# Raw-semaphore graph attention with residual layer norm: resident adjacency, looped column blocks of scores, and a transposed tail

A Trainium2 kernel in raw Bass, reviewed for correctness before it was run.

## The reference

~~~python
import numpy as np
import jax
import jax.numpy as jnp
def _softmax(x, axis=-1):
    return jax.nn.softmax(x, axis=axis)
def _gelu(x):
    return jax.nn.gelu(x, approximate=True)
def _silu(x):
    return jax.nn.silu(x)
def _sigmoid(x):
    return jax.nn.sigmoid(x)
def _layernorm(x, axis=-1, eps=1e-05):
    m = jnp.mean(x, axis=axis, keepdims=True)
    v = jnp.var(x, axis=axis, keepdims=True)
    return (x - m) / jnp.sqrt(v + eps)
def _scatter_add(tgt, idx, src, axis=0):
    return tgt.at[idx].add(src)
def _segment_sum(src, seg, n):
    return jax.ops.segment_sum(src, seg, n)
kernel_name = 'mk_adj_resnorm_d1_adj_r2_5f6a17'
def setup_inputs(seed: int=0):
    np.random.seed(seed)
    _w = jnp.asarray
    def _rec_inputs():
        import jax
        import jax.numpy as jnp
        _gk = jax.random.key(seed)
        x = -9.806e-05 + 1 * jax.random.normal(jax.random.fold_in(_gk, 1), (2048, 128), jnp.float32)
        _a = jax.random.bernoulli(jax.random.fold_in(_gk, 2), 0.00195312, (2048, 2048))
        _a = jnp.logical_or(_a, jnp.swapaxes(_a, -1, -2))
        _a = jnp.logical_or(_a, jnp.eye(2048, dtype=bool))
        _af = _a.astype(jnp.float32)
        _af = _af * jax.random.uniform(jax.random.fold_in(_gk, 3), (2048, 2048), jnp.float32, 0.05, 1)
        adj = _af
        return (x, adj)
    x, adj = _rec_inputs()
    def _L0_gnn_setup():
        import jax, jax.numpy as jnp
        import numpy as np
        N_NODE = 2048
        N_FEA_IN = 128
        N_FEA_OUT = 128
        key = jax.random.key(seed)
        k_x, k_a, k_w, k_att = jax.random.split(key, 4)
        stdv_w = 1.0 / np.sqrt(N_FEA_OUT)
        stdv_a = 1.0 / np.sqrt(2 * N_FEA_OUT)
        X = jax.random.normal(k_x, (N_NODE, N_FEA_IN), dtype=jnp.float32)
        A = jax.random.uniform(k_a, (N_NODE, N_NODE), dtype=jnp.float32)
        W = jax.random.uniform(k_w, (N_FEA_IN, N_FEA_OUT), minval=-stdv_w, maxval=stdv_w, dtype=jnp.float32)
        a = jax.random.uniform(k_att, (1, 2 * N_FEA_OUT), minval=-stdv_a, maxval=stdv_a, dtype=jnp.float32)
        return {'X': X, 'A': A, 'W': W, 'a': a}
    _L0_gnn_all = _L0_gnn_setup()
    _L0_gnn_in = {k: v for k, v in _L0_gnn_all.items() if k in ('W', 'a')}
    del _L0_gnn_all
    return {'x': x, 'adj': adj, 'L0_gnn_W': _L0_gnn_in['W'], 'L0_gnn_a': _L0_gnn_in['a']}
def reference(x, adj, L0_gnn_W, L0_gnn_a):
    import jax
    import jax.numpy as jnp
    def _L0_gnn_ref(X, A, W, a):
        import jax, jax.numpy as jnp
        import numpy as np
        N_NODE = 2048
        N_FEA_IN = 128
        N_FEA_OUT = 128
        XW = jnp.matmul(X, W)
        f = W.shape[1]
        s_col = jnp.matmul(XW, a[0, :f])
        s_row = jnp.matmul(XW, a[0, f:])
        Z1 = jax.nn.leaky_relu(s_row[:, None] + s_col[None, :], negative_slope=0.01)
        den = jnp.exp(Z1)
        num = jnp.matmul(A, den)
        att = jnp.where(num != 0, den / jnp.where(num != 0, num, 1.0), 0.0)
        H = jnp.matmul(A, jnp.matmul(att, XW))
        return H
    x = _layernorm(x + _L0_gnn_ref(x, adj, L0_gnn_W, L0_gnn_a), axis=-1)
    return x
_drawn_inputs = setup_inputs
def setup_inputs(seed=0):
    import zlib
    import numpy as np
    out = dict(_drawn_inputs(seed))
    spreads = {}
    factors = {}
    for name, (base, spread) in spreads.items():
        noise = np.random.default_rng([zlib.crc32(name.encode()), seed]).standard_normal(out[name].shape)
        drawn = base * np.exp(spread * noise) if base else spread * noise
        out[name] = jnp.asarray(drawn.astype(out[name].dtype))
    for name, factor in factors.items():
        out[name] = (out[name] * factor).astype(out[name].dtype)
    return out
~~~

## The kernel

A first version; none has passed the check yet.

The kernel keeps the whole transposed adjacency in SBUF and walks the 16 column blocks of the attention matrix, so the 2048 by 2048 score matrix is never stored. For each block it forms `den`, multiplies it by the adjacency into PSUM, divides to get a transposed attention tile, and accumulates its product with `xw` in four PSUM banks. TensorE runs one chunk ahead of the VectorE division, with two copies of `den`, `att`, `dn` and `xwp`. The tail transposes that product, applies the adjacency again, transposes back, and finishes the residual layer norm in buffers that are free by then.

~~~python
import concourse.bass as bass
from concourse import mybir
from contextlib import ExitStack
P = 128
W = 512
FEAT = 128
def graph_attention_layernorm(nc, xT, x, adjT, w, a2, out):
    F32 = mybir.dt.float32
    ALU = mybir.AluOpType
    ACT = mybir.ActivationFunctionType
    N = x.shape[0]
    NB = N // P
    NC = N // W
    NP2 = NB // 2
    SLOPE = 0.01
    EPS = 1e-5
    ctx = ExitStack()
    with ctx:
        def sb(name, shape):
            return ctx.enter_context(nc.sbuf_tensor(name, shape, F32))
        def sem(name):
            return ctx.enter_context(nc.semaphore(name))
        AT = sb("AT", [P, NB, N])
        den0 = sb("den0", [P, NB, P])
        den1 = sb("den1", [P, NB, P])
        den = [den0, den1]
        rrow = sb("rrow", [P, N])
        crow = sb("crow", [P, N])
        xw = sb("xw", [P, NB, FEAT])
        xTs = sb("xTs", [P, N])
        att = sb("att", [P, 2, W])
        zt = sb("zt", [P, W])
        dn = sb("dn", [P, 2, W])
        safe = sb("safe", [P, W])
        xwp = sb("xwp", [P, 2, FEAT])
        ws = sb("ws", [P, FEAT])
        a2s = sb("a2s", [P, 2])
        acs = sb("acs", [P, 2, P])
        ones = sb("ones", [P, P])
        ident = sb("ident", [P, P])
        rc = sb("rc", [P, NB, 2])
        epst = sb("epst", [P, 1])
        stats = sb("stats", [P, NB, 6])
        mv = sb("mv", [P, NB, 2])
        rstd = sb("rstd", [P, NB])
        xwT = den1[:, :, :].rearrange("p b j -> p (b j)")
        BT = xTs
        B = den0
        HT = crow
        xs = den1
        y = xw
        ps = ctx.enter_context(nc.psum_tensor("ps", [P, 8, W], F32))
        num = [ps[:, c, :] for c in range(NC)]
        bt = [ps[:, NC + c, :] for c in range(NC)]
        s_in = sem("inputs_loaded")
        s_at = sem("adj_loaded")
        s_x = sem("x_loaded")
        s_pool = sem("constants_set")
        s_acs = sem("a_spread")
        s_p0 = sem("setup_products")
        s_e0 = sem("setup_evicted")
        s_lz = sem("den_exponent_ready")
        s_xwp = sem("xwp_ready")
        s_den = sem("den_ready")
        s_num = sem("num_ready")
        s_dz = sem("att_exponent_ready")
        s_dn = sem("att_den_ready")
        s_att = sem("att_ready")
        s_bt = sem("bt_added")
        s_v = sem("vector_steps")
        s_bts = sem("bt_evicted")
        s_tb = sem("b_transposed")
        s_bs = sem("b_evicted")
        s_ht = sem("ht_ready")
        s_hts = sem("ht_evicted")
        s_th = sem("h_transposed")
        s_var = sem("variances_ready")
        s_std = sem("std_ready")
        s_y = sem("y_ready")
        s_out = sem("stored")
        block = ctx.enter_context(nc.Block())
        PER_CHUNK = 5
        PER_BLOCK = NC * PER_CHUNK + 1
        def before(J, c):
            return J * PER_BLOCK + 1 + c * PER_CHUNK + (c > 0)
        def masked(J, c):
            return before(J, c) + PER_CHUNK
        @block.sync
        def _(sp):
            sp.dma_start(xTs[:, :], xT).then_inc(s_in, 16)
            sp.dma_start(ws[:, :], w).then_inc(s_in, 16)
            sp.dma_start(a2s[:, :], a2).then_inc(s_in, 16)
            for b in range(NB):
                sp.dma_start(AT[:, b, :], adjT[b * P:(b + 1) * P, :]).then_inc(s_at, 16)
            sp.wait_ge(s_num, NB * NC)
            sp.dma_start(xs[:, :, :], x.rearrange("(b p) f -> p b f", p=P)).then_inc(s_x, 16)
            for h in range(2):
                sp.wait_ge(s_y, h + 1)
                sp.dma_start(out.rearrange("(b p) f -> p b f", p=P)[:, h * 8:(h + 1) * 8, :],
                             y[:, h * 8:(h + 1) * 8, :]).then_inc(s_out, 16)
            sp.wait_ge(s_out, 32)
        @block.gpsimd
        def _(pool):
            nc.gpsimd.memset(ones[:, :], 1.0).then_inc(s_pool, 1)
            nc.gpsimd.memset(epst[:, :], EPS).then_inc(s_pool, 1)
            pool.wait_ge(s_pool, 2)
            nc.gpsimd.affine_select(out=ident[:, :], in_=ones[:, :], compare_op=ALU.is_equal, fill=0.0, base=0,
                                    pattern=[[-1, P]], channel_multiplier=1).then_inc(s_pool, 1)
        @block.tensor
        def _(pe):
            pe.wait_ge(s_in, 48)
            for c in range(NC):
                mm = nc.tensor.matmul(num[c], ws[:, :], xTs[:, c * W:(c + 1) * W], start=True, stop=True)
            mm.then_inc(s_p0, 1)
            for b in range(NB):
                mm = nc.tensor.matmul(bt[b // 4][:, (b % 4) * P:(b % 4 + 1) * P], xTs[:, b * P:(b + 1) * P], ws[:, :],
                                      start=True, stop=True)
            mm.then_inc(s_p0, 1)
            pe.wait_ge(s_e0, 1)
            pe.wait_ge(s_acs, 2)
            for c in range(NC):
                mm = nc.tensor.matmul(num[c], acs[:, 1, :], xwT[:, c * W:(c + 1) * W], start=True, stop=True)
            mm.then_inc(s_p0, 1)
            pe.wait_ge(s_e0, 2)
            for c in range(NC):
                mm = nc.tensor.matmul(bt[c], acs[:, 0, :], xwT[:, c * W:(c + 1) * W], start=True, stop=True)
            mm.then_inc(s_p0, 1)
            pe.wait_ge(s_e0, 3)
            for b in range(NB):
                mm = nc.tensor.matmul(num[0][:, 2 * b:2 * b + 2], xwT[:, b * P:(b + 1) * P], a2s[:, :],
                                      start=True, stop=True)
            mm.then_inc(s_p0, 1)
            pe.wait_ge(s_e0, 5)
            pe.wait_ge(s_at, 16 * NB)
            def add_bt(J, pu, c, t, first, last):
                if c == 0:
                    pe.wait_ge(s_xwp, J + 1)
                pe.wait_ge(s_att, t + 1)
                nc.tensor.matmul(bt[c], xwp[:, pu, :], att[:, c % 2, :],
                                 start=first, stop=last).then_inc(s_bt, 1)
            def pair(J0, first, last):
                for u in range(2):
                    pe.wait_ge(s_den, J0 + u + 1)
                    for c in range(NC):
                        t = (J0 + u) * NC + c
                        if not (first and u == 0):
                            pe.wait_ge(s_v, masked(J0 + u - 1, c))
                        for k in range(NB):
                            mm = nc.tensor.matmul(num[c], den[u][:, k, :], AT[:, k, c * W:(c + 1) * W],
                                                  start=(k == 0), stop=(k == NB - 1))
                        mm.then_inc(s_num, 1)
                        if not (first and u == 0 and c == 0):
                            pu, pc = (u, c - 1) if c else (u - 1, NC - 1)
                            add_bt(J0 + pu, pu % 2, pc, t - 1, first and pu == 0, last and pu == 1)
            pair(0, True, False)
            with pe.Fori(1, NP2 - 1) as p:
                pair(2 * p, False, False)
            pair(NB - 2, False, True)
            add_bt(NB - 1, 1, NC - 1, NB * NC - 1, False, True)
            pe.wait_ge(s_pool, 3)
            pe.wait_ge(s_bts, 1)
            for b in range(NB):
                mm = nc.tensor.transpose(num[b // 4][:, (b % 4) * P:(b % 4 + 1) * P], BT[:, b * P:(b + 1) * P], ident[:, :])
            mm.then_inc(s_tb, 1)
            pe.wait_ge(s_bs, 1)
            for c in range(NC):
                for k in range(NB):
                    mm = nc.tensor.matmul(bt[c], B[:, k, :], AT[:, k, c * W:(c + 1) * W], start=(k == 0), stop=(k == NB - 1))
                mm.then_inc(s_ht, 1)
            for c in range(NC):
                pe.wait_ge(s_hts, c + 1)
                for b in range(4 * c, 4 * c + 4):
                    mm = nc.tensor.transpose(num[c][:, (b % 4) * P:(b % 4 + 1) * P], HT[:, b * P:(b + 1) * P], ident[:, :])
                mm.then_inc(s_th, 1)
        @block.scalar
        def _(act):
            act.wait_ge(s_p0, 1)
            nc.scalar.activation(xwT[:, :], ps[:, 0:4, :].rearrange("p c w -> p (c w)"), ACT.Identity).then_inc(s_e0, 1)
            act.wait_ge(s_p0, 2)
            act.wait_ge(s_e0, 1)
            nc.scalar.activation(xw[:, :, :].rearrange("p b f -> p (b f)"),
                                 ps[:, 4:8, :].rearrange("p c w -> p (c w)"), ACT.Identity).then_inc(s_e0, 1)
            def exps(J, u, first=False):
                if not first:
                    act.wait_ge(s_bt, (J - 1) * NC)
                nc.scalar.copy(xwp[:, u, :], xw[:, bass.ds(J, 1), :]).then_inc(s_xwp, 1)
                act.wait_ge(s_lz, J + 1)
                nc.scalar.activation(den[u][:, :, :], den[u][:, :, :], ACT.Exp).then_inc(s_den, 1)
            act.wait_ge(s_e0, 2)
            exps(0, 0, True)
            def pair(J0, first, last):
                for u in range(2):
                    for c in range(NC):
                        t = (J0 + u) * NC + c
                        act.wait_ge(s_dz, t + 1)
                        nc.scalar.activation(dn[:, c % 2, :], dn[:, c % 2, :], ACT.Exp).then_inc(s_dn, 1)
                        if c == 0 and not (last and u == 1):
                            exps(J0 + u + 1, 1 - u, first and u == 0)
            pair(0, True, False)
            with act.Fori(1, NP2 - 1) as p:
                pair(2 * p, False, False)
            pair(NB - 2, False, True)
            act.wait_ge(s_bt, NB * NC)
            nc.scalar.activation(BT[:, :], ps[:, 4:8, :].rearrange("p c w -> p (c w)"), ACT.Identity).then_inc(s_bts, 1)
            act.wait_ge(s_tb, 1)
            nc.scalar.activation(B[:, :, :].rearrange("p b f -> p (b f)"),
                                 ps[:, 0:4, :].rearrange("p c w -> p (c w)"), ACT.Identity).then_inc(s_bs, 1)
            for c in range(NC):
                act.wait_ge(s_ht, c + 1)
                nc.scalar.activation(HT[:, c * W:(c + 1) * W], bt[c], ACT.Identity).then_inc(s_hts, 1)
            act.wait_ge(s_var, 1)
            nc.scalar.activation(rstd[:, :], mv[:, :, 1], ACT.Sqrt, bias=epst[:, :]).then_inc(s_std, 1)
        @block.vector
        def _(dve):
            dve.wait_ge(s_pool, 2)
            dve.wait_ge(s_in, 48)
            for h in range(2):
                nc.vector.tensor_scalar(acs[:, h, :], ones[:, :], a2s[:, h:h + 1], None, ALU.mult).then_inc(s_acs, 1)
            dve.wait_ge(s_e0, 2)
            dve.wait_ge(s_p0, 3)
            nc.vector.tensor_copy(rrow[:, :], ps[:, 0:4, :].rearrange("p c w -> p (c w)")).then_inc(s_e0, 1)
            dve.wait_ge(s_p0, 4)
            nc.vector.tensor_copy(crow[:, :], ps[:, 4:8, :].rearrange("p c w -> p (c w)")).then_inc(s_e0, 1)
            dve.wait_ge(s_p0, 5)
            nc.vector.tensor_copy(rc[:, :, :].rearrange("p b t -> p (b t)"), ps[:, 0, 0:2 * NB]).then_inc(s_e0, 1)
            dve.wait_ge(s_e0, 5)
            def exponent(J, u, v):
                flat = den[u][:, :, :].rearrange("p b j -> p (b j)")
                for k in range(NB):
                    i = nc.vector.tensor_scalar(den[u][:, k, :], crow[:, bass.ds(J * P, P)], rc[:, k, 1:2], None, ALU.add)
                i.then_inc(s_v, 1)
                dve.wait_ge(s_v, v + 1)
                nc.vector.scalar_tensor_tensor(flat, flat, SLOPE, flat, ALU.mult, ALU.max).then_inc(s_lz, 1)
            exponent(0, 0, 0)
            def pair(J0, first, last):
                for u in range(2):
                    J = J0 + u
                    for c in range(NC):
                        t = J * NC + c
                        q = c % 2
                        cs = slice(c * W, (c + 1) * W)
                        v = before(J, c) - (last and u == 1 and c > 0)
                        nc.vector.tensor_scalar(zt[:, :], rrow[:, cs], rc[:, bass.ds(J, 1), 0], None, ALU.add).then_inc(s_v, 1)
                        dve.wait_ge(s_v, v + 1)
                        if not (first and u == 0 and c == 0):
                            dve.wait_ge(s_att, t)
                        nc.vector.scalar_tensor_tensor(dn[:, q, :], zt[:, :], SLOPE, zt[:, :],
                                                       ALU.mult, ALU.max).then_inc(s_dz, 1)
                        dve.wait_ge(s_dz, t + 1)
                        dve.wait_ge(s_num, t + 1)
                        nc.vector.tensor_scalar(zt[:, :], num[c], 0.0, None, ALU.is_equal).then_inc(s_v, 1)
                        dve.wait_ge(s_v, v + 2)
                        nc.vector.tensor_tensor(safe[:, :], zt[:, :], num[c], ALU.add).then_inc(s_v, 1)
                        dve.wait_ge(s_v, v + 3)
                        nc.vector.reciprocal(safe[:, :], safe[:, :]).then_inc(s_v, 1)
                        dve.wait_ge(s_dn, t + 1)
                        nc.vector.scalar_tensor_tensor(dn[:, q, :], num[c], 0.0, dn[:, q, :],
                                                       ALU.not_equal, ALU.mult).then_inc(s_v, 1)
                        dve.wait_ge(s_v, v + 5)
                        if not (first and u == 0 and c < 2):
                            dve.wait_ge(s_bt, t - 1)
                        nc.vector.tensor_tensor(att[:, q, :], dn[:, q, :], safe[:, :], ALU.mult).then_inc(s_att, 1)
                        if c == 0 and not (last and u == 1):
                            exponent(J + 1, 1 - u, v + PER_CHUNK)
            pair(0, True, False)
            with dve.Fori(1, NP2 - 1) as p:
                pair(2 * p, False, False)
            pair(NB - 2, False, True)
            dve.wait_ge(s_x, 16)
            v = 1 + NB * PER_BLOCK - 1
            for c in range(NC):
                dve.wait_ge(s_th, c + 1)
                for b in range(4 * c, 4 * c + 4):
                    nc.vector.tensor_tensor(y[:, b, :], xs[:, b, :], num[c][:, (b % 4) * P:(b % 4 + 1) * P],
                                            ALU.add).then_inc(s_v, 1)
                    v += 1
                    dve.wait_ge(s_v, v)
                    nc.vector.bn_stats(stats[:, b, :], y[:, b, :]).then_inc(s_v, 1)
                    v += 1
                    dve.wait_ge(s_v, v)
                    i = nc.vector.bn_aggr(mv[:, b, :], stats[:, b, :])
            i.then_inc(s_var, 1)
            dve.wait_ge(s_std, 1)
            nc.vector.reciprocal(rstd[:, :], rstd[:, :]).then_inc(s_v, 1)
            dve.wait_ge(s_v, v + 1)
            for b in range(NB):
                i = nc.vector.tensor_scalar(y[:, b, :], y[:, b, :], mv[:, b, 0:1], rstd[:, b:b + 1],
                                            ALU.subtract, ALU.mult)
                if b % 8 == 7:
                    i.then_inc(s_y, 1)
def kernel(x, adj, L0_gnn_W, L0_gnn_a):
    import numpy as np
    import concourse.bacc as bacc
    from concourse import mybir
    from concourse.bass_utils import run_bass_kernel_spmd
    a = np.asarray(L0_gnn_a)
    x = np.asarray(x)
    arrays = {
        "xT": np.ascontiguousarray(x.T),
        "x": np.ascontiguousarray(x),
        "adjT": np.ascontiguousarray(np.asarray(adj).T),
        "w": np.ascontiguousarray(L0_gnn_W),
        "a2": np.ascontiguousarray(a.reshape(2, FEAT).T),
    }
    nc = bacc.Bacc("TRN2", target_bir_lowering=False, num_devices=1)
    args = [nc.dram_tensor(n, v.shape, mybir.dt.from_np(v.dtype), kind="ExternalInput").ap() for n, v in arrays.items()]
    args.append(nc.dram_tensor("out", x.shape, mybir.dt.float32, kind="ExternalOutput").ap())
    graph_attention_layernorm(nc, *args)
    r = run_bass_kernel_spmd(nc, [arrays], core_ids=[0])
    return r.results[0]["out"]
~~~

## The check

The check is the build for the chip, then a run in the instruction-level simulator with its race detector on. The run must end, and the outputs must be finite and agree with the reference within bounds. The ways it can end:

A. it passes
B. a data race: two accesses to the same memory (SBUF, PSUM or DRAM) that nothing orders, a PSUM bank conflict among them
C. a semaphore race: a wait that different increments can meet, or an increment or clear that is not ordered with a wait and can change what the wait sees
D. deadlock or hang: instructions wait on each other for ever, whether the build finds the cycle, the simulator stops, or the run times out
E. NaN or inf turns up in an output or on the way
F. wrong values: finite, but they differ from the reference by more than the check allows
G. a read of memory that was never written or still holds another tile's data, or an access out of bounds
H. the build refuses the kernel: no space, an operand or instruction that the hardware rules do not allow, or a check of the builder such as low-precision accumulation
I. the chip stops the program with an error

## The review, before the run

**Space.** `AT` takes 128 KiB per partition. Six 8 KiB buffers add 48 KiB, the chunk buffers 12 KiB and the rest about 4 KiB, so the total is just over 192 KiB. The Trainium skill (SBUF — State Buffer) gives about 208 KiB usable, so it fits. `ps` takes all eight banks: `num` is 0–3 and `bt` is 4–7.

**Algebra.** `matmul(num[c], den[u][:, k, :], AT[:, k, ...])` gives num transposed, [j, i]. `rrow` plus `rc[:, J, 0]` is s_row[i] + s_col[j] in the same layout. `crow` plus `rc[:, k, 1:2]` is the [k, j] layout needed for the stationary side. `max(0.01*z, z)` is the leaky ReLU. The tail's two transposes and its product with `AT` give H in row layout.

**Count of `s_v`.** `exponent(0, 0, 0)` adds 1, each chunk adds 5, and each block but the last adds one more exponent.
- `before(0,0)`=1, `before(0,1)`=7 and `before(1,0)`=22 all match the program order.
- For J=15 and c>0 the subtracted 1 accounts for the missing exponent.
- The total is 1+16·20+15 = 336, the tail's starting `v`.
- PE's `masked(J0 + u - 1, c)` only names blocks up to 14, so it needs no correction.

**`num` banks.** DVE's last read is the `not_equal` step, the fifth increment of the chunk, and PE waits for exactly that value before reusing bank c. Before the tail transposes, PE has passed `s_att` ≥ 64.

**`bt` banks.** `start` is true only for J=0 in each bank and `stop` only for J=15. No other group uses those banks while they accumulate.

**Double buffers.**
- `att[q]` waits for `s_bt` ≥ t−1, the add of chunk t−2.
- `dn[q]` and `safe` are covered by `dve.wait_ge(s_att, t)`.
- `xwp[u]` waits for `(J - 1) * NC`, all four adds of block J−2.
- `den[1-u]` is rewritten after `s_num` ≥ 4J+1, so every product of block J−1 has finished.
- `zt` is rewritten only after the waits on its readers.

**Aliases.** `xwT` in `den1` is dead once `s_p0` reaches 5. The load of `xs` waits for `s_num` ≥ 64. `HT` in `crow` follows `s_lz` ≥ 16 on ScalarE. `y` in `xw` follows the last `xwp` copy through PE. ScalarE never waits on `s_pool` for `epst`, but `s_var` carries that order from DVE.

**Deadlock.** PE's order is mm(t), add(t−1), mm(t+1). ScalarE's exps(J+1) needs add(J−1,3), which follows mm(J,0). That product needs only `s_den` ≥ J+1, already posted. DVE's exponent(J+1) comes after att(J,0), which needs nothing from the blocked exps. No cycle exists.

**Semaphores.** ScalarE and DVE both increment `s_e0`, but DVE first waits for 2, so the values are ordered. Waits on DMA semaphores shared by several transfers (48, 256, 32) need every transfer.

**Packed banks.** Several starting products share a bank in the setup and the transposes. The Trainium skill (PSUM — Partial Sum Buffer) says a start clears bits and not data, and none of these groups accumulates across products.

**Numerics.** Everything is fp32. Exponents stay small and the diagonal keeps num positive. Variance is biased, with eps added before the square root. Every element of `stats`, `mv`, `att` and `xwp` is written before it is read.

**Least trusted place.** The builder's acceptance of the loop-indexed operands is the open question. `nc.scalar.copy(xwp[:, u, :], xw[:, bass.ds(J, 1), :])` has a [128,128] output and a [128,1,128] input, which a strict shape check would refuse. `rc[:, bass.ds(J, 1), 0]` is a pointer scalar at a register-held offset. The many waits with computed values also need registers. No line shown settles these, though each names the right bytes and stays in range: the loop reaches J+1 = 14 at most.

Chances: A 0.64, B 0.06, C 0.03, D 0.04, E 0.01, F 0.04, G 0.02, H 0.14, I 0.02.

Forecast: A

## The result

The version passed the check.

## Why

The pass rests on counts that agree on every trip and on reuse of each buffer only after its last reader. The lines below show how; none of the slips named was run.

**The `s_v` count.** Each chunk adds five, and each block but the last adds one more in `exponent`. At block 15, `before(15, 0)` is 316, and chunk 0 ends at 321 with no exponent after it. The formula gives `before(15, 1)` = 322, so `v = before(J, c) - (last and u == 1 and c > 0)` brings it back to 321. Without that correction, chunk 1's first write would bring the semaphore to 322 while VectorE waited for 323, its own later increment, and it would hang. The total is 336, which the tail's `v = 1 + NB * PER_BLOCK - 1` matches.

**`num` reuse.** Three VectorE instructions read `num[c]`, and the last is the `ALU.not_equal` step, the chunk's fifth increment. `pe.wait_ge(s_v, masked(J0 + u - 1, c))` waits for that fifth. A `masked` smaller by one would no longer name that read, but the bank would still be covered: before mm(t) TensorE has passed add(t−2), whose wait for `s_att` ≥ t−1 already follows chunk t−4's `not_equal`.

**`bt` accumulation.** Block 0's add for chunk 3 is issued with u = 1, because adds trail by one chunk. The flag is `first and pu == 0`, which still covers it. Had it tested `u`, that add would have had no start, and on a chip it would have added onto the s_col values the setup left in the bank.

**`xwp` and `den`.** `act.wait_ge(s_bt, (J - 1) * NC)` covers all four adds of block J−2, the last reader of `xwp[u]`. `dve.wait_ge(s_num, t + 1)` at c = 0 precedes `exponent(J + 1, 1 - u, ...)`, so TensorE has finished block J−1's products on the copy being rewritten.

**Progress.** TensorE issues mm(J,0), then add(J−1,3). ScalarE runs the exponential of chunk (J,0), then `exps` for J+1, which waits for that add. The matmul waits for `s_den` ≥ J+1 and for the mask of (J−1,0), both reached earlier. The add waits for att(J−1,3), whose ScalarE exponential also came earlier. So ScalarE waits on TensorE, and nothing TensorE still needs lies behind that wait.

**Aliases.** `sp.wait_ge(s_num, NB * NC)` keeps the load of `xs` out of `den1` until the last product has read it. An earlier load could have overwritten live `den` values.

**Numerics.** The adjacency's diagonal is at least 0.05 and `den` is positive, so `num` is never zero. The spread of z is about a third, so the exponentials stay of order one.

**What is not settled.** There is no run with a wait removed, so no wait is shown to be necessary. The zero-mask path is never taken with these inputs. The size of the error against the reference is not shown.

## On a chip

A simulator pass does not show how ScalarE's fitted Exp and Sqrt round on silicon; the Trainium skill (ScalarE: Activation LUTs) reports errors up to 165 and 58 units in the last place over [1,2), small beside a normalised output, but the check's bound is not shown. Timing, and the accuracy of fp32 matmuls on the device, are not run and rest on nothing shown.

## The review in hindsight

The forecast was right. The deciding step was the `s_v` count carried to 336, with the correction at the last block tied to the missing exponent; VectorE's waits on its own steps and TensorE's `masked` wait use that count, while other releases go through `s_att`, `s_bt` and `s_num`.

One statement was too short. The deadlock paragraph says of mm(J,0) "That product needs only `s_den` ≥ J+1, already posted", but the code also has `pe.wait_ge(s_v, masked(J0 + u - 1, c))` before it. For c = 0 this names chunk 0 of block J−1, which VectorE has passed, so the conclusion stands. The paragraph also leaves out that add(J−1,3) waits for `s_att` ≥ 4J.

"Exponents stay small" was stated without a number, though the reference's ranges give one.

The 0.14 on the build went to the loop-indexed operands, including the [128,1,128] input of the copy. The pass shows that the builder and simulator accepted them. Nothing printed before the run could have decided that, so keeping some doubt there was fair.

## What to carry to other kernels

When a loop counts semaphore values by formula and its first or last trip does less work, compute the value at that trip's entry and at the code after the loop, and compare both with the increments actually issued. When one engine's work trails another's by a step, check that the first and last flags follow the trailing index and not the current one. For each reused bank, find its last reader and confirm that the writer waits for that instruction's completion.
